# Early expert-network schedule: block order for networks 0 to 2, second-half input split moved to the vector engine, and router steps moved

A Trainium2 kernel in raw Bass, reviewed for correctness before it was run.

## The reference

~~~python
import numpy as np
import jax
import jax.numpy as jnp
def _softmax(x, axis=-1):
    return jax.nn.softmax(x, axis=axis)
def _gelu(x):
    return jax.nn.gelu(x, approximate=True)
def _silu(x):
    return jax.nn.silu(x)
def _sigmoid(x):
    return jax.nn.sigmoid(x)
def _layernorm(x, axis=-1, eps=1e-05):
    m = jnp.mean(x, axis=axis, keepdims=True)
    v = jnp.var(x, axis=axis, keepdims=True)
    return (x - m) / jnp.sqrt(v + eps)
def _scatter_add(tgt, idx, src, axis=0):
    return tgt.at[idx].add(src)
def _segment_sum(src, seg, n):
    return jax.ops.segment_sum(src, seg, n)
kernel_name = 'mk_xattn_ffn_d1_seqx_r8_0f091e'
def setup_inputs(seed: int=0):
    np.random.seed(seed)
    _w = jnp.asarray
    def _rec_inputs():
        import jax
        import jax.numpy as jnp
        _rk = jax.random.key(seed)
        x = 0.0002417 + 0.9998 * jax.random.normal(jax.random.fold_in(_rk, 1), (2, 512, 128), jnp.float32)
        _lenS = 512 - jax.random.randint(jax.random.fold_in(_rk, 7), (2,), 0, max(1, 512 // 4) + 1, jnp.int32)
        _lenS2 = 77 - jax.random.randint(jax.random.fold_in(_rk, 8), (2,), 0, max(1, 77 // 4) + 1, jnp.int32)
        _ctx_1024P = jax.random.normal(jax.random.fold_in(_rk, 11), (2, 16, 128), jnp.float32)
        _ctx_1024c = jax.random.dirichlet(jax.random.fold_in(_rk, 511), 0.3 * jnp.ones((16,), jnp.float32), (2, 77))
        _ctx_1024t = jnp.einsum('bsk,bkd->bsd', _ctx_1024c, _ctx_1024P)
        _ctx_1024t = _ctx_1024t * jax.lax.rsqrt(jnp.mean(jnp.square(_ctx_1024t)) + 1e-12) * 0.953939
        ctx_1024 = 7.22013e-05 + 1.00017 * (_ctx_1024t + 0.3 * jax.random.normal(jax.random.fold_in(_rk, 611), (2, 77, 128), jnp.float32))
        _validS = jnp.arange(512)[None, :] < _lenS[:, None]
        _validS2 = jnp.arange(77)[None, :] < _lenS2[:, None]
        _causal = jnp.tril(jnp.ones((512, 512), dtype=bool))
        mask_Bx1xSxS2_ik1 = jnp.where(jnp.broadcast_to(_validS2[:, None, None, :], (2, 1, 512, 77)), 1, 0).astype(jnp.int32)
        return (x, ctx_1024, mask_Bx1xSxS2_ik1)
    x, ctx_1024, mask_Bx1xSxS2_ik1 = _rec_inputs()
    def _L0_xattn_setup():
        import jax, jax.numpy as jnp
        import numpy as np
        EMBED = 128
        HEADS = 16
        HEAD_DIM = EMBED // HEADS
        B, S = (4, 256)
        key = jax.random.key(seed)
        ks = jax.random.split(key, 9)
        inp = {'values': jax.random.normal(ks[0], (B, S, EMBED), jnp.float32), 'keys': jax.random.normal(ks[1], (B, S, EMBED), jnp.float32), 'queries': jax.random.normal(ks[2], (B, S, EMBED), jnp.float32), 'mask': jax.random.randint(ks[3], (B, 1, S, S), 0, 2, jnp.int32), 'Wv': jax.random.normal(ks[4], (HEAD_DIM, HEAD_DIM), jnp.float32) / np.sqrt(HEAD_DIM), 'Wk': jax.random.normal(ks[5], (HEAD_DIM, HEAD_DIM), jnp.float32) / np.sqrt(HEAD_DIM), 'Wq': jax.random.normal(ks[6], (HEAD_DIM, HEAD_DIM), jnp.float32) / np.sqrt(HEAD_DIM), 'Wo': jax.random.normal(ks[7], (EMBED, EMBED), jnp.float32) / np.sqrt(EMBED), 'bo': jax.random.normal(ks[8], (EMBED,), jnp.float32) * 0.01}
        return inp
    _L0_xattn_all = _L0_xattn_setup()
    _L0_xattn_in = {k: v for k, v in _L0_xattn_all.items() if k in ('Wv', 'Wk', 'Wq', 'Wo', 'bo')}
    del _L0_xattn_all
    def _L0_ffn_setup():
        import jax, jax.numpy as jnp
        import numpy as np
        TOP_K = 2
        def _mlp(x, w_fc, w_proj):
            return jnp.square(jax.nn.relu(x @ w_fc.T)) @ w_proj.T
        key = jax.random.key(seed)
        ks = jax.random.split(key, 6)
        B, S, D, E = (4, 256, 128, 8)
        d_ff = 4 * D
        x = jax.random.normal(ks[0], (B, S, D), dtype=jnp.float32)
        router_w = jax.random.normal(ks[1], (E, D), dtype=jnp.float32) * 0.02
        w_fc = jax.random.normal(ks[2], (E, d_ff, D), dtype=jnp.float32) * 0.02
        w_proj = jax.random.normal(ks[3], (E, D, d_ff), dtype=jnp.float32) * 0.02
        shared_fc = jax.random.normal(ks[4], (d_ff, D), dtype=jnp.float32) * 0.02
        shared_proj = jax.random.normal(ks[5], (D, d_ff), dtype=jnp.float32) * 0.02
        return {'x': x, 'router_w': router_w, 'w_fc': w_fc, 'w_proj': w_proj, 'shared_fc': shared_fc, 'shared_proj': shared_proj}
    _L0_ffn_all = _L0_ffn_setup()
    _L0_ffn_in = {k: v for k, v in _L0_ffn_all.items() if k in ('router_w', 'w_fc', 'w_proj', 'shared_fc', 'shared_proj')}
    del _L0_ffn_all
    return {'x': x, 'ctx_1024': ctx_1024, 'mask_Bx1xSxS2_ik1': mask_Bx1xSxS2_ik1, 'L0_xattn_Wv': _L0_xattn_in['Wv'], 'L0_xattn_Wk': _L0_xattn_in['Wk'], 'L0_xattn_Wq': _L0_xattn_in['Wq'], 'L0_xattn_Wo': _L0_xattn_in['Wo'], 'L0_xattn_bo': _L0_xattn_in['bo'], 'L0_ffn_router_w': _L0_ffn_in['router_w'], 'L0_ffn_w_fc': _L0_ffn_in['w_fc'], 'L0_ffn_w_proj': _L0_ffn_in['w_proj'], 'L0_ffn_shared_fc': _L0_ffn_in['shared_fc'], 'L0_ffn_shared_proj': _L0_ffn_in['shared_proj']}
def reference(x, ctx_1024, mask_Bx1xSxS2_ik1, L0_xattn_Wv, L0_xattn_Wk, L0_xattn_Wq, L0_xattn_Wo, L0_xattn_bo, L0_ffn_router_w, L0_ffn_w_fc, L0_ffn_w_proj, L0_ffn_shared_fc, L0_ffn_shared_proj):
    import jax
    import jax.numpy as jnp
    def _L0_xattn_ref(values, keys, queries, mask, Wv, Wk, Wq, Wo, bo):
        import jax, jax.numpy as jnp
        import numpy as np
        EMBED = 128
        HEADS = 16
        HEAD_DIM = EMBED // HEADS
        B, S = (4, 256)
        N, q_len = (queries.shape[0], queries.shape[1])
        v_len, k_len = (values.shape[1], keys.shape[1])
        v = values.reshape(N, v_len, HEADS, HEAD_DIM)
        k = keys.reshape(N, k_len, HEADS, HEAD_DIM)
        q = queries.reshape(N, q_len, HEADS, HEAD_DIM)
        v = jnp.einsum('nlhd,ed->nlhe', v, Wv)
        k = jnp.einsum('nlhd,ed->nlhe', k, Wk)
        q = jnp.einsum('nlhd,ed->nlhe', q, Wq)
        energy = jnp.einsum('nqhd,nkhd->nhqk', q, k)
        energy = jnp.where(mask == 0, jnp.float32(-1e+20), energy)
        attention = jax.nn.softmax(energy / np.sqrt(EMBED).astype(np.float32), axis=3)
        out = jnp.einsum('nhql,nlhd->nqhd', attention, v).reshape(N, q_len, EMBED)
        return out @ Wo.T + bo
    def _L0_ffn_ref(x, router_w, w_fc, w_proj, shared_fc, shared_proj):
        import jax, jax.numpy as jnp
        import numpy as np
        TOP_K = 2
        def _mlp(x, w_fc, w_proj):
            return jnp.square(jax.nn.relu(x @ w_fc.T)) @ w_proj.T
        B, S, D = x.shape
        E = router_w.shape[0]
        T = B * S
        flat = x.reshape(T, D)
        logits = flat @ router_w.T
        probs = jax.nn.softmax(logits.astype(jnp.float32), axis=-1)
        topk_p, topk_i = jax.lax.top_k(probs, TOP_K)
        topk_w = (topk_p / jnp.maximum(topk_p.sum(-1, keepdims=True), 1e-09)).astype(flat.dtype)
        combine = jnp.zeros((T, E), dtype=flat.dtype)
        combine = combine.at[jnp.arange(T)[:, None], topk_i].add(topk_w)
        out = jnp.zeros_like(flat)
        for e in range(E):
            out = out + _mlp(flat, w_fc[e], w_proj[e]) * combine[:, e:e + 1]
        out = out + _mlp(flat, shared_fc, shared_proj)
        return out.reshape(B, S, D)
    x = x + _L0_xattn_ref(ctx_1024, ctx_1024, _layernorm(x, axis=-1), mask_Bx1xSxS2_ik1, L0_xattn_Wv, L0_xattn_Wk, L0_xattn_Wq, L0_xattn_Wo, L0_xattn_bo)
    x = x + _L0_ffn_ref(_layernorm(x, axis=-1), L0_ffn_router_w, L0_ffn_w_fc, L0_ffn_w_proj, L0_ffn_shared_fc, L0_ffn_shared_proj)
    return x
_drawn_inputs = setup_inputs
def setup_inputs(seed=0):
    import zlib
    import numpy as np
    out = dict(_drawn_inputs(seed))
    spreads = {}
    factors = {'L0_xattn_bo': 5.91,
     'L0_ffn_router_w': 3.577,
     'L0_ffn_w_fc': 3.433,
     'L0_ffn_w_proj': 3.087,
     'L0_ffn_shared_fc': 2.922}
    for name, (base, spread) in spreads.items():
        noise = np.random.default_rng([zlib.crc32(name.encode()), seed]).standard_normal(out[name].shape)
        drawn = base * np.exp(spread * noise) if base else spread * noise
        out[name] = jnp.asarray(drawn.astype(out[name].dtype))
    for name, factor in factors.items():
        out[name] = (out[name] * factor).astype(out[name].dtype)
    return out
~~~

## The kernel before

This version passed the check below.

Parts that the change does not touch are left out, as marked.

~~~python
from collections import namedtuple
from contextlib import ExitStack
import concourse.bass as bass
from concourse import mybir
F32 = mybir.dt.float32
F32R = mybir.dt.float32r
BF16 = mybir.dt.bfloat16
I32 = mybir.dt.int32
ALU = mybir.AluOpType
ACT = mybir.ActivationFunctionType
AX_X = mybir.AxisListType.X
P = 128
B, S, D = 2, 512, 128
NT = B * S // P
TB = S // P
H, HD = 16, 8
SK = 77
SKP = 80
UH = H // 2
JH = 4
NU = NT * 2
UPB = TB * 2
CH = UH * SKP // P
NE = 8
NN = NE + 1
FF = 512
FT = FF // P
BPN = B * FT
NB = NN * BPN
LAG = 6
LOOP = (4, 2)
TLAG = 3
PNR = 4
WARM = 9
EPS = 1e-5
MASKED = -1e20
SCALE = 1.0 / float(D) ** 0.5
SMALL = 3 * HD
Net = namedtuple("Net", "n half odd")
def net(n):
    return Net(n, n // 2, n % 2)
def following(m):
    return Net(m.n + 1, m.half + 1 if m.odd else m.half, 1 - m.odd)
def preceding(m):
    return Net(m.n - 1, m.half if m.odd else m.half - 1, 1 - m.odd)
def slot_of(m):
    return 1 - m.odd
def known(m):
    return isinstance(m.n, int)
UNITS = [(0, 0), (1, 0), (0, 1), (2, 0), (1, 1), (2, 1)] + [(n, h) for n in range(3, NN) for h in range(B)]
BLOCKS = [(net(n), h, f) for n, h in UNITS for f in range(FT)]
EARLY = 3 * BPN
def number(block):
    m, h, f = block
    if known(m):
        return UNITS.index((m.n, h)) * FT + f
    return BPN * m.n + FT * h + f
def back(block, d):
    m, h, f = block
    if known(m):
        return BLOCKS[number(block) - d]
    q = FT * h + f - d
    return (m, q // FT, q % FT) if q >= 0 else (preceding(m), (q + BPN) // FT, (q + BPN) % FT)
def place(block):
    m, h, f = block
    return number(block) % BPN if known(m) else FT * h + f
def on_pool(block):
    m, h, f = block
    return f == FT - 1 or (known(m) and BPN * m.n < EARLY and f == 1)
def low_count(block):
    m, h, f = block
    if known(m):
        return sum(on_pool(b) == on_pool(block) for b in BLOCKS[:number(block) + 1])
    early = EARLY // FT
    if on_pool(block):
        return early + 2 * m.n + h + 1
    return 3 * (2 * m.n + h) + f + 1 - early
def xs_number(m, h):
    return 2 * h + m.n - 1 if known(m) and m.n < 3 else 2 * (m.n - 1) + h
def xattn_moe(nc, x, ctx_t, mask, small, wo_r, bo, w_all, out):
    ctx = ExitStack()
    with ctx:
        def sb(name, shape, dt):
            return ctx.enter_context(nc.sbuf_tensor(name, shape, dt))
        def sem(name):
            return ctx.enter_context(nc.semaphore(name))
        root_dram = nc.dram_tensor("root_dram", (NE, B * S), F32).ap()
# ... lines 88 to 153 left out
        hid_r = sb("hid_r", [P, 2, S], F32)
        hid = sb("hid", [P, FT, S], F32)
        y_t = prob_t[:, 0, 0:B, :]
        y_out = xn
        ps = ctx.enter_context(nc.psum_tensor("ps", [P, 8, 512], F32))
        PROB_BANK = (4, 5)
        Y_BANK = (4, 5)
        PV_BANK, MISC_BANK = 6, 7
        ROOT_BANK = (6, 7)
        SPREAD_BANK = (5, 6)
        X_BANK = (6, 7, 4, 5)
# ... lines 165 to 183 left out
        pt_done, pt_read, pv_half, attn_read, proj_o = (sem(n) for n in (
            "pt_done", "pt_read", "pv_half", "attn_read", "proj_o"))
        x2_done, xt2_done, xn2_read, x2_hi_done, x2_lo_done = (sem(n) for n in (
            "x2_done", "xt2_done", "xn2_read", "x2_hi_done", "x2_lo_done"))
        logit_done, logit_read, rexp_done, top2_done, root_done, root_t_done, root_t_read = (
            sem(n) for n in ("logit_done", "logit_read", "rexp_done", "top2_done", "root_done",
# ... lines 190 to 195 left out
        hid_lo_pool_done = sem("hid_lo_pool_done")
        up_done, relu_done, square_done, hid_hi_done, hid_lo_done, down_done = (sem(n) for n in (
            "up_done", "relu_done", "square_done", "hid_hi_done", "hid_lo_done", "down_done"))
        y_read, y_t_done, y_ready = sem("y_read"), sem("y_t_done"), sem("y_ready")
        def at_least(eng, s, n):
            if not isinstance(n, int) or n > 0:
                eng.wait_ge(s, n)
        def heads_of(bank):
            return ps[:, bank, 0:JH * SK].rearrange("p (j k) -> p j k", k=SK)
        def wait_low(eng, b):
            eng.wait_ge(hid_lo_pool_done if on_pool(b) else hid_lo_done, low_count(b))
        def part_of(part):
            return slice(part * FF, (part + 1) * FF)
        UP, DOWN = 0, 1
        def split_weights(m):
            if known(m) and m.n == 2:
                return w_hi_2, w_lo_2
            return w_hi[:, slot_of(m), :], w_lo[:, slot_of(m), :]
        def split_input(m, h):
            if known(m) and (m.n == 0 or (m.n, h) == (1, 1)):
                return x2_hi[:, h if m.n == 0 else 0, :], x2_lo[:, h if m.n == 0 else 0, :]
            return xs_hi[:, h, :], xs_lo[:, h, :]
        def run_networks(eng, network):
            first, pairs = LOOP
            for n in range(3, first):
                network(net(n))
            with eng.Fori(0, pairs) as k:
                network(Net(2 * k + first, k + first // 2, 0))
                network(Net(2 * k + first + 1, k + first // 2, 1))
            for n in range(first + 2 * pairs, NN):
                network(net(n))
        block = ctx.enter_context(nc.Block())
        @block.sync
        def _(sp):
            x_v = x.rearrange("(t p) d -> p t d", p=P)
            sp.dma_start(x_sb[:, 0:TB, :], x_v[:, 0:TB, :]).then_inc(x_in[0], 16)
            sp.dma_start(ctx_sb[:, :], ctx_t).then_inc(ctx_in, 16)
            mask_v = mask.rearrange("(t p) k -> p t k", p=P)
            for b in range(B):
# ... lines 235 to 250 left out
            for n in range(4):
                load_w(net(n), UP)
                load_w(net(n), DOWN)
            for h in range(B):
                sp.wait_ge(root_t_read, h + 1)
# ... lines 256 to 258 left out
                for n in (2, 3):
                    load_root(net(n), h)
            for n in range(4, NN):
                load_w(net(n), UP)
                for h in range(B):
                    load_root(net(n), h)
                load_w(net(n), DOWN)
            out_v = out.rearrange("(t p) d -> p t d", p=P)
            for h in range(B):
# ... lines 268 to 272 left out
        def _(pool):
# ... lines 274 to 287 left out
            link(pool.memset(minus_half[:, :], -0.5))
            def root_inverse(i, which, g):
                pool.wait_ge(var_ready, i + 1)
                pool.tensor_tensor(rstd[:, which, g * TB:(g + 1) * TB], var_eps[:, which, g * TB:(g + 1) * TB],
# ... lines 292 to 317 left out
            def split_lo(m, part):
                at = part_of(part)
                hi, lo = split_weights(m)
                pool.wait_ge(w_hi_done[part], m.n + 1)
                pool.tensor_tensor(lo[:, at], w_raw[:, slot_of(m), at], hi[:, at].bitcast(F32),
                                   ALU.subtract).then_inc(w_lo_done[part], 1)
            def key_blocks_low(half):
                pool.wait_ge(kq_split, 2)
# ... lines 326 to 330 left out
            for k in range(NU):
# ... lines 332 to 345 left out
                if k in (8, 9, 10, 11):
                    split_lo(net((k - 8) // 2), k % 2)
                if k == 15:
                    root_inverse(2, 1, 0)
            def roots(b):
                pool.wait_ge(top2_done, b + 1)
# ... lines 352 to 356 left out
                pool.wait_ge(root_done, b + 1)
            def scale_x(m, h):
                pool.wait_ge(root_in[slot_of(m)][h], 16 * m.half)
                pool.wait_ge(xs_lo_done, xs_number(preceding(m), h) + 1)
                pool.tensor_tensor(xs[:, h, :], xn2_t[:, h, :], root_b[:, slot_of(m), h, :], ALU.mult)\
                    .then_inc(xs_done, 1)
            def hid_low(b):
                pool.wait_ge(hid_hi_done, number(b) + 1)
                pool.tensor_tensor(hid_lo[:, place(b), :], hid[:, b[2], :], hid_hi[:, place(b), :].bitcast(F32),
                                   ALU.subtract).then_inc(hid_lo_pool_done, 1)
            def x2_low(b):
                pool.wait_ge(x2_hi_done, b + 1)
                pool.tensor_tensor(x2_lo[:, b, :], xn2_t[:, b, :], x2_hi[:, b, :].bitcast(F32), ALU.subtract)\
                    .then_inc(x2_lo_done, 1)
            x2_low(0)
            split_lo(net(2), UP)
            split_lo(net(2), DOWN)
            roots(0)
            root_inverse(3, 1, 1)
            for i in range(1, EARLY - 1, 2):
                hid_low(BLOCKS[i])
                if i == 3:
                    scale_x(net(2), 0)
                    x2_low(1)
                if i == 9:
                    roots(1)
                if i == 15:
                    scale_x(net(2), 1)
                if i == 17:
                    scale_x(net(3), 0)
                if i == 19:
                    split_lo(net(3), UP)
            scale_x(net(3), 1)
            def network(m):
                last = known(m) and m.n == NN - 1
                early = known(m) and m.n == 3
                if not last:
                    scale_x(following(m), 0)
                if not early:
                    split_lo(m, DOWN)
                hid_low(back((m, 0, 0), 1))
                if early:
                    split_lo(m, DOWN)
                if not last:
                    split_lo(following(m), UP)
                    scale_x(following(m), 1)
                hid_low((m, 0, FT - 1))
            run_networks(pool, network)
            hid_low(BLOCKS[NB - 1])
        @block.scalar
        def _(act):
# ... lines 408 to 410 left out
            act.wait_ge(kv_done, 1)
            act.activation(k_t[:, :], ps[:, PROB_BANK[0], 0:B * SK], ACT.Copy).then_inc(kv_read, 1)
            act.activation(v_t[:, :, :].rearrange("p b k -> p (b k)"),
                           ps[:, PROB_BANK[0], 256:256 + B * SK], ACT.Copy).then_inc(kv_read, 1)
            for t in range(TB):
                act.wait_ge(xt_done, t + 1)
                act.activation(xn_hi[:, 0, t * P:(t + 1) * P], ps[:, X_BANK[t], 0:P], ACT.Copy)\
                    .then_inc(xn_hi_done, 1)
            def exps(k):
# ... lines 420 to 423 left out
            def read_transposed(k):
                b, half, qt = k // UPB, k % UPB // TB, k % TB
                if b > 0:
                    act.wait_ge(pv_half, half + 1)
                at = 0
                for i, cnt in enumerate((3, CH - 3)):
                    act.wait_ge(pt_done, 2 * k + i + 1)
                    act.activation(prob_t[:, half, at:at + cnt, qt * P:(qt + 1) * P],
                                   ps[:, PROB_BANK[i], 0:cnt * P].rearrange("p (c q) -> p c q", q=P),
                                   ACT.Copy).then_inc(pt_read, 1)
                    at += cnt
            def read_attn(b):
                act.wait_ge(pv_half, 2 * b + 2)
                if b > 0:
                    act.wait_ge(proj_o, b)
                act.activation(attn_t[:, :], ps[:, PV_BANK, :], ACT.Copy).then_inc(attn_read, 1)
            def read_xn2(b):
                act.wait_ge(xt2_done, TB * (b + 1))
                act.activation(xn2_t[:, b, :], ps[:, MISC_BANK, :], ACT.Copy).then_inc(xn2_read, 1)
                act.wait_ge(xn2_read, b + 1)
                act.activation(x2_hi[:, b, :], xn2_t[:, b, :], ACT.Copy).then_inc(x2_hi_done, 1)
            def split_hi(m, part):
                slot, at = slot_of(m), part_of(part)
                act.wait_ge(w_in[slot][part], 16 * (m.half + 1))
                if known(m) and m.n == 2:
                    act.wait_ge(score_done, NU)
                elif not known(m) or m.n > 2:
                    before = preceding(preceding(m))
                    act.wait_ge((up_done, down_done)[part], number((before, B - 1, FT - 1)) + 1)
                act.activation(split_weights(m)[0][:, at], w_raw[:, slot, at], ACT.Copy)\
                    .then_inc(w_hi_done[part], 1)
            def router_exp(b):
                act.wait_ge(logit_read, b + 1)
                act.activation(r_exp[:, b, :, :], r_exp[:, b, :, :], ACT.Exp).then_inc(rexp_done, 1)
            for k in range(NU + TLAG):
                if k == 15:
                    read_attn(0)
                if k < NU:
                    exps(k)
                if k == 6:
                    act.wait_ge(xt_done, NT)
                    act.activation(xn_hi[:, 1, :], ps[:, PV_BANK, :], ACT.Copy).then_inc(xn_hi_done, 1)
                if 3 <= k < 8:
                    r = k - 3
                    act.wait_ge(vt_done, r + 1)
                    act.activation(vblk[:, 4 * r:4 * r + 4, :],
                                   ps[:, MISC_BANK, :].rearrange("p (c q) -> p c q", q=P), ACT.Copy)\
                        .then_inc(vblk_ready, 1)
                if k >= TLAG:
                    read_transposed(k - TLAG)
                if k in (8, 9, 10, 11):
                    split_hi(net((k - 8) // 2), k % 2)
                if k in (16, 17):
                    split_hi(net(2), k % 2)
                if k == 18:
                    read_xn2(0)
            def relu(b):
                i, f = number(b), b[2]
                act.wait_ge(up_done, i + 1)
                at_least(act, square_done, i - 1)
                act.activation(hid_r[:, f % 2, :], ps[:, f, :], ACT.Relu).then_inc(relu_done, 1)
            def square(b):
                i, f = number(b), b[2]
                act.wait_ge(relu_done, i + 1)
                if not isinstance(i, int) or i >= FT:
                    wait_low(act, back(b, FT))
                act.activation(hid[:, f, :], hid_r[:, f % 2, :], ACT.Square).then_inc(square_done, 1)
            def read_root(b):
                act.wait_ge(root_t_done, b + 1)
                act.activation(root_t[:, b, :], ps[0:TB * NE, ROOT_BANK[b], 0:P], ACT.Copy).then_inc(root_t_read, 1)
            router_exp(0)
            read_attn(1)
            for i in range(EARLY):
                relu(BLOCKS[i])
                if i not in (0, 4, 8):
                    square(BLOCKS[i - 1])
                if i in (3, 7):
                    square(BLOCKS[i])
                if i == 3:
                    read_root(0)
                if i == 7:
                    read_xn2(1)
                    router_exp(1)
                if i == 15:
                    read_root(1)
                if i == 20:
                    split_hi(net(3), UP)
            def network(m):
                for h in range(B):
                    for f in range(FT):
                        relu((m, h, f))
                        square(back((m, h, f), 1))
                        if known(m) and m.n == 3 and (h, f) == (0, 3):
                            split_hi(m, DOWN)
                        if not (known(m) and m.n == NN - 1):
                            if (h, f) == (0, 1):
                                split_hi(following(m), UP)
                            if (h, f) == (B - 1, FT - 1):
                                split_hi(following(m), DOWN)
            run_networks(act, network)
            square(BLOCKS[NB - 1])
            for h in range(B):
                act.wait_ge(down_done, NB if h else NB - FT)
                act.activation(y_t[:, h, :], ps[:, Y_BANK[h], :], ACT.Copy).then_inc(y_read, 1)
        @block.vector
        def _(dve):
# ... lines 530 to 536 left out
            def layer_norm_stats(which, src, g):
# ... lines 538 to 543 left out
                dve.tensor_scalar(var_eps[:, which, g * TB:(g + 1) * TB], mv[:, which, g * TB:(g + 1) * TB, 1],
                                  EPS, None, ALU.add).then_inc(var_ready, 1)
            def layer_norm_apply(i, which, src, dst, g):
                dve.wait_ge(rstd_ready, i + 1)
                for t in range(g * TB, (g + 1) * TB):
                    dve.tensor_scalar(dst[:, t, :], src[:, t, :], mv[:, which, t, 0:1],
                                      rstd[:, which, t:t + 1], ALU.subtract, ALU.mult).then_inc(xn_ready, 1)
            dve.memset(warm[:, :], 0.0).then_inc(warm_ready, 1)
            dve.wait_ge(head_ready, 1)
# ... lines 553 to 564 left out
            dve.wait_ge(kq_split, 1)
            dve.tensor_tensor(kq_lo[:, :, :], kq, kq_hi[:, :, :].bitcast(F32), ALU.subtract).then_inc(kq_split, 1)
            def key_blocks(dst, src, b, half, ready):
                heads = slice(half * UH, half * UH + UH)
# ... lines 569 to 575 left out
            for t in range(TB):
                dve.wait_ge(xn_hi_done, t + 1)
                dve.tensor_tensor(xn_lo[:, 0, t * P:(t + 1) * P], ps[:, X_BANK[t], 0:P],
                                  xn_hi[:, 0, t * P:(t + 1) * P].bitcast(F32), ALU.subtract).then_inc(xn_lo_done, 1)
            def scores_max(k):
                dve.wait_ge(score_done, k + 1)
# ... lines 582 to 585 left out
            def scores_sub(k):
                dve.wait_ge(max_done, k + 1)
                at_least(dve, exp_done, k - 1)
                dve.tensor_tensor(s_sub[:, k % 2, :, :].rearrange("p (g j) k -> p g j k", j=JH),
                                  ps[:, 2 * (k % 2):2 * (k % 2) + 2, 0:JH * SK]
                                  .rearrange("p g (j k) -> p g j k", k=SK),
                                  s_max[:, k % 2, :].rearrange("p (g j) -> p g j", j=JH).unsqueeze(3)
                                  .broadcast_to([P, 2, JH, SK]), ALU.subtract).then_inc(sub_done, 1)
            def probs_sum(k):
                dve.wait_ge(exp_done, k + 1)
# ... lines 596 to 607 left out
            for k in range(NU + 1):
# ... lines 609 to 627 left out
                if k == 7:
                    dve.wait_ge(xn_hi_done, TB + 1)
                    dve.tensor_tensor(xn_lo[:, 1, :], ps[:, PV_BANK, :], xn_hi[:, 1, :].bitcast(F32),
                                      ALU.subtract).then_inc(xn_lo_done, 1)
                if k == 16:
                    residual(0)
                    layer_norm_stats(1, x2, 0)
                    layer_norm_apply(2, 1, x2, xn2, 0)
            def router_sub(b):
                dve.wait_ge(logit_done, b + 1)
                logits = ps[:, (MISC_BANK, PV_BANK)[b], 0:TB * NE].rearrange("p (t e) -> p t e", e=NE)
                link(dve.tensor_reduce(r_s[:, 0, :], logits, AX_X, ALU.max))
                dve.tensor_tensor(r_exp[:, b, :, :], logits,
                                  r_s[:, 0, :].unsqueeze(2).broadcast_to([P, TB, NE]), ALU.subtract)\
                    .then_inc(logit_read, 1)
            def over_experts(a):
                return a.unsqueeze(2).broadcast_to([P, TB, NE])
            order = prio[:, :].unsqueeze(1).broadcast_to([P, TB, NE])
            def router_first(b):
                dve.wait_ge(rexp_done, b + 1)
                link(dve.tensor_reduce(r_s[:, 0, :], r_exp[:, b, :, :], AX_X, ALU.add))
# ... lines 649 to 653 left out
                link(dve.tensor_reduce(r_s[:, 4, :], r_a[:, :, :], AX_X, ALU.max))
            def router_second(b):
                link(dve.tensor_tensor(r_sel[:, b, 0, :, :], r_a[:, :, :], over_experts(r_s[:, 4, :]), ALU.is_equal))
                link(dve.scalar_tensor_tensor(r_a[:, :, :], r_sel[:, b, 0, :, :], -2.0, r_p[:, :, :],
                                              ALU.mult, ALU.add))
                link(dve.tensor_reduce(r_s[:, 3, :], r_a[:, :, :], AX_X, ALU.max))
            def router_weight(b):
                step(dve.tensor_tensor(r_a[:, :, :], r_a[:, :, :], over_experts(r_s[:, 3, :]), ALU.is_equal))
                link(dve.tensor_tensor(r_s[:, 6, :], r_s[:, 2, :], r_s[:, 3, :], ALU.add))
                step(dve.tensor_tensor(r_a[:, :, :], r_a[:, :, :], order, ALU.mult))
                link(dve.tensor_scalar(r_s[:, 6, :], r_s[:, 6, :], 1e-9, None, ALU.max))
                step(dve.tensor_reduce(r_s[:, 5, :], r_a[:, :, :], AX_X, ALU.max))
                link(dve.reciprocal(r_s[:, 7, :], r_s[:, 6, :]))
                step(dve.tensor_tensor(r_sel[:, b, 1, :, :], r_a[:, :, :], over_experts(r_s[:, 5, :]), ALU.is_equal))
                dve.wait_ge(dve_step, steps[0])
                dve.tensor_tensor(r_w[:, b, :, :], r_s[:, 2:4, :],
                                  r_s[:, 7, :].unsqueeze(1).broadcast_to([P, 2, TB]), ALU.mult)\
                   .then_inc(top2_done, 1)
            def hid_high(b):
                i = number(b)
                dve.wait_ge(square_done, i + 1)
                at_least(dve, down_done, i - BPN + 1)
                dve.tensor_copy(hid_hi[:, place(b), :], hid[:, b[2], :]).then_inc(hid_hi_done, 1)
            def hid_low(b):
                dve.wait_ge(hid_hi_done, number(b) + 1)
                dve.tensor_tensor(hid_lo[:, place(b), :], hid[:, b[2], :], hid_hi[:, place(b), :].bitcast(F32),
                                  ALU.subtract).then_inc(hid_lo_done, 1)
            def split_xs(m, h):
                if known(m) and m.n == 1:
                    dve.wait_ge(xs_first_done, h + 1)
                else:
                    dve.wait_ge(xs_done, 2 * (m.n - 2) + h + 1)
                if known(m) and (m.n, h) == (1, 1):
                    dve.wait_ge(up_done, number((net(0), 0, FT - 1)) + 1)
                elif not (known(m) and (m.n == 1 or (m.n, h) == (2, 1))):
                    dve.wait_ge(up_done, number((preceding(m), h, FT - 1)) + 1)
                hi, lo = split_input(m, h)
                dve.tensor_copy(hi, xs[:, h, :]).then_inc(xs_hi_done, 1)
                dve.wait_ge(xs_hi_done, xs_number(m, h) + 1)
                dve.tensor_tensor(lo, xs[:, h, :], hi.bitcast(F32), ALU.subtract)\
                    .then_inc(xs_lo_done, 1)
            def scale_x_first(h):
                dve.wait_ge(spread_done, h + 1)
                dve.tensor_tensor(xs[:, h, :], xn2_t[:, h, :], ps[:, SPREAD_BANK[h], :], ALU.mult)\
                    .then_inc(xs_first_done, 1)
                split_xs(net(1), h)
            dve.wait_ge(const_ready, 1)
            router_sub(0)
            router_first(0)
            router_second(0)
            router_weight(0)
            residual(1)
            def hidden(b, prev):
                hid_high(b)
                if prev is not None and not on_pool(prev):
                    hid_low(prev)
            for i in range(EARLY):
                hidden(BLOCKS[i], BLOCKS[i - 1] if i else None)
                if i == 1:
                    scale_x_first(0)
                if i == 3:
                    layer_norm_stats(1, x2, 1)
                    layer_norm_apply(3, 1, x2, xn2, 1)
                if i == 7:
                    split_xs(net(2), 0)
                    router_sub(1)
                if i in (8, 9, 10):
                    (router_first, router_second, router_weight)[i - 8](1)
                if i == 14:
                    scale_x_first(1)
                if i == 17:
                    split_xs(net(2), 1)
                if i == 21:
                    split_xs(net(3), 0)
                if i == 23:
                    split_xs(net(3), 1)
            def network(m):
                for h in range(B):
                    for f in range(FT):
                        hidden((m, h, f), back((m, h, f), 1))
                        if f == FT - 1 and not (known(m) and m.n == NN - 1):
                            split_xs(following(m), h)
            run_networks(dve, network)
            for h in range(B):
                dve.wait_ge(y_t_done, h + 1)
                dve.tensor_tensor(y_out[:, h * TB:(h + 1) * TB, :],
                                  ps[:, (PV_BANK, MISC_BANK)[h], :].rearrange("p (t d) -> p t d", d=D),
                                  x2[:, h * TB:(h + 1) * TB, :], ALU.add).then_inc(y_ready, 1)
        @block.tensor
        def _(pe):
            def three(out_ap, w, wl, m, ml, start, stop):
                pe.matmul(out_ap, lhsT=w, rhs=m, start=start, stop=False)
                pe.matmul(out_ap, lhsT=w, rhs=ml, start=False, stop=False)
                return pe.matmul(out_ap, lhsT=wl, rhs=m, start=False, stop=stop)
            pe.wait_ge(warm_ready, 1)
            for _ in range(WARM):
# ... lines 750 to 752 left out
            def bd_of(i):
                return bd[:, i, :, :].rearrange("p h e -> p (h e)")
            pe.matmul(ps[:, PROB_BANK[0], 0:B * SK], lhsT=bd_of(0), rhs=ctx_sb[:, :], start=True, stop=True)
            pe.matmul(ps[:, PROB_BANK[0], 256:256 + B * SK], lhsT=bd_of(2), rhs=ctx_sb[:, :],
# ... lines 757 to 775 left out
            def scores(k):
                b, half, qt = k // UPB, k % UPB // TB, k % TB
                if k < TB:
                    pe.wait_ge(xn_lo_done, k + 1)
                if b == 0 and qt == 0:
                    pe.wait_ge(kblk_hi_ready, half + 1)
                    pe.wait_ge(kblk_lo_ready, half + 1)
# ... lines 783 to 822 left out
            def project_out(b):
                pe.wait_ge(attn_read, b + 1)
                if b == 0:
                    pe.wait_ge(wo_in, 16)
                    pe.wait_ge(vblk_ready, 5)
                else:
                    pe.wait_ge(logit_read, b)
                for t in range(TB):
                    last = pe.matmul(ps[:, MISC_BANK, t * P:(t + 1) * P], lhsT=attn_t[:, t * P:(t + 1) * P],
                                     rhs=wo_sb[:, 0:D], start=True, stop=True)
                last.then_inc(proj_o, 1)
# ... lines 834 to 836 left out
            for k in range(NU + TLAG):
# ... lines 838 to 841 left out
                if 3 <= k < 8:
# ... lines 843 to 851 left out
                    for j in range(4):
                        c = 4 * r + j
                        last = pe.transpose(ps[:, MISC_BANK, j * P:(j + 1) * P], flat[:, c * P:(c + 1) * P],
                                            ident[:, :])
                    last.then_inc(vt_done, 1)
# ... lines 857 to 865 left out
                    project_out(0)
                if k == 18:
                    pe.wait_ge(x2_done, 1)
                    transpose_x(2, xn2, 0, MISC_BANK, xt2_done)
            def logits(b):
                pe.wait_ge(xn2_read, b + 1)
                if b == 1:
                    pe.wait_ge(root_t_read, 1)
                for t in range(TB):
                    last = pe.matmul(ps[:, (MISC_BANK, PV_BANK)[b], t * NE:(t + 1) * NE], lhsT=xn2_t[:, b, t * P:(t + 1) * P],
                                     rhs=wo_sb[:, D:D + NE], start=True, stop=True)
                last.then_inc(logit_done, 1)
            def transpose_root(b):
                pe.wait_ge(root_done, b + 1)
                if b == 0:
                    pe.wait_ge(attn_read, 2)
                else:
                    pe.wait_ge(xn2_read, 2)
                pe.transpose(ps[0:TB * NE, ROOT_BANK[b], 0:P], root[:, b, :, :].rearrange("p t e -> p (t e)"),
                             ident[:, :]).then_inc(root_t_done, 1)
            def spread_root(b):
                if b == 0:
                    pe.wait_ge(pt_read, 2 * NU)
                else:
                    pe.wait_ge(logit_read, 2)
                pe.wait_ge(root_done, b + 1)
                for t in range(TB):
                    last = pe.transpose(ps[:, SPREAD_BANK[b], t * P:(t + 1) * P],
                                        root[:, b, t, 0:1].broadcast_to([P, P]), ident[:, :])
                last.then_inc(spread_done, 1)
            def up(b):
                m, h, f = b
                i = number(b)
                first = known(m) and m.n == 0
                if isinstance(i, int) and i < FT:
                    pe.wait_ge(sub_done, NU - 1 + f // 2)
                at_least(pe, relu_done, i - FT + 1)
                w_h, w_l = split_weights(m)
                if h == 0 and f == 0:
                    pe.wait_ge(w_lo_done[UP], m.n + 1)
                if f == 0:
                    if first:
                        pe.wait_ge(x2_lo_done, h + 1)
                    else:
                        pe.wait_ge(xs_lo_done, xs_number(m, h) + 1)
                hi, lo = split_input(m, h)
                w = slice(f * P, (f + 1) * P)
                three(ps[:, f, :], w_h[:, w], w_l[:, w], hi, lo, True, True)\
                    .then_inc(up_done, 1)
            def down(b):
                m, h, f = b
                at = place(b)
                w_h, w_l = split_weights(m)
                if known(m) and m.n == 0 and f == 0:
                    if h == 0:
                        pe.wait_ge(pt_read, 2 * NU)
                    else:
                        pe.wait_ge(xs_first_done, 1)
                if h == 0 and f == 0:
                    pe.wait_ge(w_lo_done[DOWN], m.n + 1)
                wait_low(pe, b)
                w = slice(FF + f * P, FF + (f + 1) * P)
                three(ps[:, Y_BANK[h], :], w_h[:, w], w_l[:, w], hid_hi[:, at, :], hid_lo[:, at, :],
                      known(m) and m.n == 0 and f == 0, known(m) and m.n == NN - 1 and f == FT - 1)\
                    .then_inc(down_done, 1)
            pv(1, CH)
            logits(0)
            for c in range(CH + 1, 2 * CH):
                pv(1, c)
            for i in range(EARLY):
                up(BLOCKS[i])
                if i == 1:
                    project_out(1)
                if i == 3:
                    spread_root(0)
                    transpose_root(0)
                    down(BLOCKS[0])
                if i in (4, 5):
                    down(BLOCKS[i - 3])
                if i == 7:
                    pe.wait_ge(x2_done, 2)
                    transpose_x(3, xn2, 1, MISC_BANK, xt2_done)
                    down(BLOCKS[3])
                    logits(1)
                if i >= 10:
                    down(BLOCKS[i - LAG])
                if i == 14:
                    spread_root(1)
                    transpose_root(1)
            def network(m):
                for h in range(B):
                    for f in range(FT):
                        up((m, h, f))
                        down(back((m, h, f), LAG))
            run_networks(pe, network)
            for b in BLOCKS[NB - LAG:]:
                down(b)
            for h in range(B):
                pe.wait_ge(y_read, h + 1)
                bank = (PV_BANK, MISC_BANK)[h]
                for t in range(TB):
                    last = pe.transpose(ps[:, bank, t * P:(t + 1) * P], y_t[:, h, t * P:(t + 1) * P], ident[:, :])
                last.then_inc(y_t_done, 1)
def kernel(x, ctx_1024, mask_Bx1xSxS2_ik1, L0_xattn_Wv, L0_xattn_Wk, L0_xattn_Wq, L0_xattn_Wo, L0_xattn_bo,
           L0_ffn_router_w, L0_ffn_w_fc, L0_ffn_w_proj, L0_ffn_shared_fc, L0_ffn_shared_proj):
    import numpy as np
    import concourse.bacc as bacc
    from concourse.bass_utils import run_bass_kernel_spmd
    up = np.concatenate([np.asarray(L0_ffn_shared_fc)[None], np.asarray(L0_ffn_w_fc)]).transpose(0, 2, 1)
    down = np.concatenate([np.asarray(L0_ffn_shared_proj)[None], np.asarray(L0_ffn_w_proj)])
    down = down.reshape(NN, D, FT, P).transpose(0, 3, 2, 1).reshape(NN, P, FF)
    arrays = {
        "x": np.asarray(x).reshape(B * S, D),
# ... lines 979 to 988 left out
    for name, a in arrays.items():
        arrays[name] = a = np.ascontiguousarray(a)
        args.append(nc.dram_tensor(name, a.shape, mybir.dt.from_np(a.dtype), kind="ExternalInput").ap())
    args.append(nc.dram_tensor("out", (B * S, D), F32, kind="ExternalOutput").ap())
    xattn_moe(nc, *args)
    r = run_bass_kernel_spmd(nc, [arrays], core_ids=[0])
    return r.results[0]["out"].reshape(B, S, D)
~~~

## The change

The change reorders the first six units so that networks 0, 1 and 2 run on the first half of the tokens before any of them runs on the second half. That gives the second half's layer norm, transpose and router chain more time before the tensor engine needs its results. Network 2 now takes its split input from the freed `x2_hi`/`x2_lo` slot 0. The split of the second half's normalised input moves from the scalar and pool engines to the vector engine, which reads the transposed tile straight from PSUM, and the router and root steps shift to match.

~~~diff
--- before.py
+++ after.py
@@ -46,9 +46,10 @@
 def slot_of(m):
     return 1 - m.odd
 def known(m):
     return isinstance(m.n, int)
-UNITS = [(0, 0), (1, 0), (0, 1), (2, 0), (1, 1), (2, 1)] + [(n, h) for n in range(3, NN) for h in range(B)]
+UNITS = [(n, h) for h in range(B) for n in range(3)] + \
+    [(n, h) for n in range(3, NN) for h in range(B)]
 BLOCKS = [(net(n), h, f) for n, h in UNITS for f in range(FT)]
 EARLY = 3 * BPN
 def number(block):
     m, h, f = block
@@ -211,10 +212,11 @@
             if known(m) and m.n == 2:
                 return w_hi_2, w_lo_2
             return w_hi[:, slot_of(m), :], w_lo[:, slot_of(m), :]
         def split_input(m, h):
-            if known(m) and (m.n == 0 or (m.n, h) == (1, 1)):
-                return x2_hi[:, h if m.n == 0 else 0, :], x2_lo[:, h if m.n == 0 else 0, :]
+            if known(m) and m.n in (0, 2):
+                at = h if m.n == 0 else 0
+                return x2_hi[:, at, :], x2_lo[:, at, :]
             return xs_hi[:, h, :], xs_lo[:, h, :]
         def run_networks(eng, network):
             first, pairs = LOOP
             for n in range(3, first):
@@ -371,14 +373,13 @@
             x2_low(0)
             split_lo(net(2), UP)
             split_lo(net(2), DOWN)
             roots(0)
-            root_inverse(3, 1, 1)
             for i in range(1, EARLY - 1, 2):
                 hid_low(BLOCKS[i])
                 if i == 3:
+                    root_inverse(3, 1, 1)
                     scale_x(net(2), 0)
-                    x2_low(1)
                 if i == 9:
                     roots(1)
                 if i == 15:
                     scale_x(net(2), 1)
@@ -439,10 +440,11 @@
                 act.activation(attn_t[:, :], ps[:, PV_BANK, :], ACT.Copy).then_inc(attn_read, 1)
             def read_xn2(b):
                 act.wait_ge(xt2_done, TB * (b + 1))
                 act.activation(xn2_t[:, b, :], ps[:, MISC_BANK, :], ACT.Copy).then_inc(xn2_read, 1)
-                act.wait_ge(xn2_read, b + 1)
-                act.activation(x2_hi[:, b, :], xn2_t[:, b, :], ACT.Copy).then_inc(x2_hi_done, 1)
+                if b == 0:
+                    act.wait_ge(xn2_read, b + 1)
+                    act.activation(x2_hi[:, b, :], xn2_t[:, b, :], ACT.Copy).then_inc(x2_hi_done, 1)
             def split_hi(m, part):
                 slot, at = slot_of(m), part_of(part)
                 act.wait_ge(w_in[slot][part], 16 * (m.half + 1))
                 if known(m) and m.n == 2:
@@ -494,16 +496,16 @@
             router_exp(0)
             read_attn(1)
             for i in range(EARLY):
                 relu(BLOCKS[i])
-                if i not in (0, 4, 8):
+                if i not in (0, FT):
                     square(BLOCKS[i - 1])
-                if i in (3, 7):
+                if i == FT - 1:
                     square(BLOCKS[i])
-                if i == 3:
                     read_root(0)
                 if i == 7:
                     read_xn2(1)
+                if i == 8:
                     router_exp(1)
                 if i == 15:
                     read_root(1)
                 if i == 20:
@@ -677,16 +679,24 @@
             def hid_low(b):
                 dve.wait_ge(hid_hi_done, number(b) + 1)
                 dve.tensor_tensor(hid_lo[:, place(b), :], hid[:, b[2], :], hid_hi[:, place(b), :].bitcast(F32),
                                   ALU.subtract).then_inc(hid_lo_done, 1)
+            def split_x2(b):
+                dve.wait_ge(xt2_done, TB * (b + 1))
+                dve.tensor_copy(x2_hi[:, b, :], ps[:, MISC_BANK, :]).then_inc(x2_hi_done, 1)
+                dve.wait_ge(x2_hi_done, b + 1)
+                dve.tensor_tensor(x2_lo[:, b, :], ps[:, MISC_BANK, :], x2_hi[:, b, :].bitcast(F32), ALU.subtract)\
+                    .then_inc(x2_lo_done, 1)
             def split_xs(m, h):
                 if known(m) and m.n == 1:
                     dve.wait_ge(xs_first_done, h + 1)
                 else:
                     dve.wait_ge(xs_done, 2 * (m.n - 2) + h + 1)
-                if known(m) and (m.n, h) == (1, 1):
-                    dve.wait_ge(up_done, number((net(0), 0, FT - 1)) + 1)
-                elif not (known(m) and (m.n == 1 or (m.n, h) == (2, 1))):
+                if known(m) and m.n == 2:
+                    dve.wait_ge(up_done, number((net(2 * h), 0, FT - 1)) + 1)
+                elif known(m) and m.n == 3:
+                    dve.wait_ge(up_done, number((net(1), h, FT - 1)) + 1)
+                elif not known(m) or m.n > 3:
                     dve.wait_ge(up_done, number((preceding(m), h, FT - 1)) + 1)
                 hi, lo = split_input(m, h)
                 dve.tensor_copy(hi, xs[:, h, :]).then_inc(xs_hi_done, 1)
                 dve.wait_ge(xs_hi_done, xs_number(m, h) + 1)
@@ -707,20 +717,27 @@
                 hid_high(b)
                 if prev is not None and not on_pool(prev):
                     hid_low(prev)
             for i in range(EARLY):
-                hidden(BLOCKS[i], BLOCKS[i - 1] if i else None)
+                if i == 1:
+                    hid_low(BLOCKS[0])
+                hidden(BLOCKS[i], BLOCKS[i - 1] if i > 1 else None)
                 if i == 1:
                     scale_x_first(0)
                 if i == 3:
                     layer_norm_stats(1, x2, 1)
                     layer_norm_apply(3, 1, x2, xn2, 1)
+                if i == 4:
+                    split_xs(net(2), 0)
+                if i == 6:
+                    split_x2(1)
+                    router_sub(1)
                 if i == 7:
-                    split_xs(net(2), 0)
-                    router_sub(1)
-                if i in (8, 9, 10):
-                    (router_first, router_second, router_weight)[i - 8](1)
-                if i == 14:
+                    router_first(1)
+                    router_second(1)
+                if i == 8:
+                    router_weight(1)
+                if i == 13:
                     scale_x_first(1)
                 if i == 17:
                     split_xs(net(2), 1)
                 if i == 21:
@@ -880,8 +897,9 @@
                 if b == 0:
                     pe.wait_ge(attn_read, 2)
                 else:
                     pe.wait_ge(xn2_read, 2)
+                    pe.wait_ge(x2_lo_done, 2)
                 pe.transpose(ps[0:TB * NE, ROOT_BANK[b], 0:P], root[:, b, :, :].rearrange("p t e -> p (t e)"),
                              ident[:, :]).then_inc(root_t_done, 1)
             def spread_root(b):
                 if b == 0:
@@ -945,12 +963,13 @@
                 if i == 7:
                     pe.wait_ge(x2_done, 2)
                     transpose_x(3, xn2, 1, MISC_BANK, xt2_done)
                     down(BLOCKS[3])
+                if i == 8:
                     logits(1)
                 if i >= 10:
                     down(BLOCKS[i - LAG])
-                if i == 14:
+                if i == 13:
                     spread_root(1)
                     transpose_root(1)
             def network(m):
                 for h in range(B):
~~~

## The check

The check is the build for the chip, then a run in the instruction-level simulator with its race detector on. The run must end, and the outputs must be finite and agree with the reference within bounds. The ways it can end:

A. it passes
B. a data race: two accesses to the same memory (SBUF, PSUM or DRAM) that nothing orders, a PSUM bank conflict among them
C. a semaphore race: a wait that different increments can meet, or an increment or clear that is not ordered with a wait and can change what the wait sees
D. deadlock or hang: instructions wait on each other for ever, whether the build finds the cycle, the simulator stops, or the run times out
E. NaN or inf turns up in an output or on the way
F. wrong values: finite, but they differ from the reference by more than the check allows
G. a read of memory that was never written or still holds another tile's data, or an access out of bounds
H. the build refuses the kernel: no space, an operand or instruction that the hardware rules do not allow, or a check of the builder such as low-precision accumulation
I. the chip stops the program with an error

## The review, before the run

**Block order and counts (safe).**
- Blocks 0-11 are now (0,0), (1,0), (2,0) and 12-23 are (0,1), (1,1), (2,1). From n = 3 on, `number` still equals 8n + 4h + f, so the loop formulas hold.
- `f` is still i % 4, so `back(b, FT)`, `place` and the odd/even pool split keep their meaning.
- Vector still issues `hid_low` in the order 0, 2, 4, ..., and block 0 is issued once, because `i > 1` drops the second call.
- `Y_BANK[1]` still starts with (0,1), now block 12, behind `xs_first_done >= 1`.

**Reuse of the split inputs (safe).**
- (2,0) overwrites `x2_hi[:, 0]` after `up_done >= 4`. (2,1) overwrites it after `up_done >= 12`.
- (3,0) overwrites `xs_hi[:, 0]` after 8, and (3,1) overwrites `xs_hi[:, 1]` after 20. These match the last readers.
- `split_xs` keeps the order (1,0), (2,0), (1,1), (2,1), (3,0), (3,1), so `xs_number` gives 0 to 5 as before. `xs_done` waits are 1 to 4, in pool's order.
- Network 3's weights replace network 1's after `up_done`/`down_done >= 20`, which is still right.

**Deadlock (none found).**
- Vector's i = 3 layer norm needs pool's `root_inverse(3, 1, 1)`. Pool reaches it after `hid_low(BLOCKS[3])`, which needs only `hid_high(3)`, already issued.
- `split_xs(net(2), 0)` at i = 4 needs `scale_x(net(2), 0)`, whose root DMA follows `read_root(0)` at scalar i = 3.
- `split_x2(1)` at vector i = 6 needs the transposes at tensor i = 7. These need `relu_done >= 4`, `x2_done >= 2` and the layer norm already applied.
- `router_sub(1)` needs `logits(1)` at tensor i = 8, behind `up(8)`, which needs `xs_lo_done >= 2` from vector i = 4.
- Scalar runs `router_exp(1)` after `square(7)`, so vector's `hid_high(7)` and `router_first(1)` are both served.
- `spread_root(1)` at i = 13 needs pool's `roots(1)`, which needs only vector i = 8 and 9.

**Shared semaphores (safe).** `x2_hi_done` is raised by scalar and then vector, `x2_lo_done` by pool and then vector. The second increment follows `hid_high(6)`, hence `up(0)`, hence the first increments and the waits for 1.

**Operands and numerics (safe).** The subtraction in `split_x2` has one PSUM input and one SBUF input. It computes the same high and low parts as before. The wait on `x2_hi_done` orders its read after the copy.

**PSUM bank 7 (least trusted).** `transpose_x(3, xn2, 1, MISC_BANK, xt2_done)` fills the bank, and two engines now read it:
- Scalar, in `read_xn2(1)`: `act.wait_ge(xt2_done, TB * (b + 1))`, then an activation over `ps[:, MISC_BANK, :]`.
- Vector, in `split_x2(1)`: `dve.wait_ge(xt2_done, TB * (b + 1))`, then a copy and a subtraction over the same 128 x 512 region.

Both wait for `xt2_done >= 8` and nothing else. Neither `xn2_read` nor `x2_lo_done` stands between the two readers. The new `pe.wait_ge(x2_lo_done, 2)` protects only the later overwrite by `transpose_root(1)`.

Vector makes two passes over the bank. Scalar has only `relu(7)` and `square(6)` in front of its read, so an overlap is likely.

The Trainium skill's page "PSUM — Partial Sum Buffer" says any two different engines on one bank and quadrant must be ordered, a scalar read against a vector read included. It reports that colliding reads raise an error and mostly return wrong data.

Elsewhere in the code shown, the kernel keeps this order. Vector reads `X_BANK[t]` and `PV_BANK` only after `xn_hi_done`, that is, after scalar's read. The old version had only scalar read bank 7 here.

No bytes are written by either access, so a detector that ignores read pairs would pass the kernel. That is the main doubt. Making `split_x2` wait for `xn2_read >= b + 1` would close it.

Chances: A 0.37, B 0.55, C 0.02, D 0.02, E 0.005, F 0.015, G 0.01, H 0.005, I 0.005.

Forecast: B.

## The result

The version failed with a data race.

~~~text
PsumBankConflict: PSUM bank conflict (core 0): DVE READ(ps) and the earlier Activation READ(ps) both use PSUM bank 7, partitions 0-31, and nothing orders them: the earlier instruction is Activation instruction #89 and engine DVE is only synchronized with Activation instructions through #88. Two engines may not access one 2048-byte PSUM bank within the same 32-partition quadrant at the same time, reads included and whether or not their bytes overlap (here partitions 0-127 on Activation and 0-127 on DVE): the bank is one single-ported RAM per partition and the hardware does not arbitrate. On trn2 the NEFF runs to completion and NRT reports TRAINIUM_NC_ERROR_TYPE_PSUM_COLLISION (NRT_EXEC_COMPLETED_WITH_ERR, code 1004), a colliding read can return corrupted data and a colliding Activation or DVE write is mostly dropped; measured for every pairing of a PE write, an Activation read or write and a DVE read or write in one block, clean across quadrants and across banks. Order the two with a semaphore wait, or put them on different banks. (neuron-cc's scheduler fences such pairs, in a pass concourse does not run; Tile serializes the accesses to each PSUM bank.)
Prior Instruction I-599 : ACT Activation wait:S[xt2_done]>=8 out=[dt.float32@xn2_t_set+512:[[1024, 128], [1, 512]]] in=[dt.float32@ps_set+3584:[[4096, 128], [1, 512]], 0, 1, 0] func=ActivationFunctionType.Copy  update:S[xn2_read]++1
Current Instruction I-1369 : DVE TensorCopy wait:S[xt2_done]>=8 out=[dt.float32r@x2_hi_set+512:[[1024, 128], [1, 512]]] in=[dt.float32@ps_set+3584:[[4096, 128], [1, 512]]]  update:S[x2_hi_done]++1
~~~

## The repair

A later version passed the same check. Against the failing version:

~~~diff
--- before.py
+++ after.py
@@ -675,22 +675,22 @@
                 i = number(b)
                 dve.wait_ge(square_done, i + 1)
                 at_least(dve, down_done, i - BPN + 1)
                 dve.tensor_copy(hid_hi[:, place(b), :], hid[:, b[2], :]).then_inc(hid_hi_done, 1)
             def hid_low(b):
                 dve.wait_ge(hid_hi_done, number(b) + 1)
                 dve.tensor_tensor(hid_lo[:, place(b), :], hid[:, b[2], :], hid_hi[:, place(b), :].bitcast(F32),
                                   ALU.subtract).then_inc(hid_lo_done, 1)
             def split_x2(b):
-                dve.wait_ge(xt2_done, TB * (b + 1))
-                dve.tensor_copy(x2_hi[:, b, :], ps[:, MISC_BANK, :]).then_inc(x2_hi_done, 1)
+                dve.wait_ge(xn2_read, b + 1)
+                dve.tensor_copy(x2_hi[:, b, :], xn2_t[:, b, :]).then_inc(x2_hi_done, 1)
                 dve.wait_ge(x2_hi_done, b + 1)
-                dve.tensor_tensor(x2_lo[:, b, :], ps[:, MISC_BANK, :], x2_hi[:, b, :].bitcast(F32), ALU.subtract)\
+                dve.tensor_tensor(x2_lo[:, b, :], xn2_t[:, b, :], x2_hi[:, b, :].bitcast(F32), ALU.subtract)\
                     .then_inc(x2_lo_done, 1)
             def split_xs(m, h):
                 if known(m) and m.n == 1:
                     dve.wait_ge(xs_first_done, h + 1)
                 else:
                     dve.wait_ge(xs_done, 2 * (m.n - 2) + h + 1)
                 if known(m) and m.n == 2:
                     dve.wait_ge(up_done, number((net(2 * h), 0, FT - 1)) + 1)
                 elif known(m) and m.n == 3:
@@ -892,19 +892,18 @@
                     last = pe.matmul(ps[:, (MISC_BANK, PV_BANK)[b], t * NE:(t + 1) * NE], lhsT=xn2_t[:, b, t * P:(t + 1) * P],
                                      rhs=wo_sb[:, D:D + NE], start=True, stop=True)
                 last.then_inc(logit_done, 1)
             def transpose_root(b):
                 pe.wait_ge(root_done, b + 1)
                 if b == 0:
                     pe.wait_ge(attn_read, 2)
                 else:
                     pe.wait_ge(xn2_read, 2)
-                    pe.wait_ge(x2_lo_done, 2)
                 pe.transpose(ps[0:TB * NE, ROOT_BANK[b], 0:P], root[:, b, :, :].rearrange("p t e -> p (t e)"),
                              ident[:, :]).then_inc(root_t_done, 1)
             def spread_root(b):
                 if b == 0:
                     pe.wait_ge(pt_read, 2 * NU)
                 else:
                     pe.wait_ge(logit_read, 2)
                 pe.wait_ge(root_done, b + 1)
                 for t in range(TB):
~~~

## Which parts matter

Each of these was run through the same check:

- only the part of the repair at lines 684 to 687 (from `dve.wait_ge(xt2_done, TB * (b + 1))`) of the failing version: passed the check
- only the part of the repair at lines 901 to 901 (from `pe.wait_ge(x2_lo_done, 2)`) of the failing version: failed with a data race, as before

## Why

The fault is in the new `split_x2`, called as `split_x2(1)` at vector trip i = 6. It opens with `dve.wait_ge(xt2_done, TB * (b + 1))` and then reads `ps[:, MISC_BANK, :]` twice, in a copy and in a subtraction. On scalar, `read_xn2(1)` opens with `act.wait_ge(xt2_done, TB * (b + 1))` and reads the same region. `MISC_BANK` is 7 and TB is 4, so both engines wait for `xt2_done` to reach 8. The tensor engine's transposes are ordered before both reads, but neither reader is ordered against the other.

The order already present stops one scalar instruction short.
- Scalar issues one square at each of trips 1 and 2, two at trip 3, none at trip 4, and one at each of trips 5, 6 and 7. `square(BLOCKS[6])` at trip 7 is therefore the seventh increment of `square_done`.
- At trip 7 the copy in `read_xn2(1)` comes directly after that square.
- On vector, `hid_high(BLOCKS[6])` waits for `square_done` of 7 just before `split_x2(1)`. Block 5 is on pool, so no `hid_low` stands between them.

Vector thus knows that scalar has finished `square(6)` and nothing later. This agrees with the message: the earlier access is Activation instruction #89, and vector "is only synchronized with Activation instructions through #88". In the other direction, the scalar copy waits only for `xt2_done`, so it is not held until vector has finished. The two printed instructions, I-599 and I-1369, both carry `wait:S[xt2_done]>=8` and both read `ps` at element offset 3584, which is 7 x 512.

The old version had no such pair here. Scalar read bank 7 once into `xn2_t`, and both halves of the split were made from `xn2_t` in SBUF.

The repair at lines 684 to 687 makes `split_x2` wait for `xn2_read` and take both of its inputs from `xn2_t[:, b, :]`. This takes these two vector accesses off bank 7 altogether, and the wait orders the reads of `xn2_t` after scalar has written it. That is a cure and not a silencing, since the conflicting access no longer exists. The run of this part alone passed, so it is sufficient.

Removing `pe.wait_ge(x2_lo_done, 2)` has nothing to do with the failure. Run alone, it failed with the same race. The wait was there to keep `transpose_root(1)` from overwriting bank 7 while `split_x2` read it, but `up(BLOCKS[12])`, one tensor trip earlier, already waits for `x2_lo_done` of 2. Once vector no longer reads that bank there, scalar's read is the one to protect, and `pe.wait_ge(xn2_read, 2)` does so. The full repair passed without the extra wait.

A smaller change would keep the PSUM reads and only replace the first wait by `xn2_read >= b + 1`. It would put both vector reads after scalar's read, with the tensor engine's `x2_lo_done` wait kept. That is not run.

The evidence does not settle whether the two reads overlapped in simulated time, or whether any output would have been wrong. The checker objects to the missing order. The subtraction in `split_x2` has no order against the scalar read either, but the message names only the copy.

## On a chip

Yes, if the two reads overlap in time, which no run here shows, though the same `xt2_done` count releases both. The Trainium skill's page "PSUM — Partial Sum Buffer" reports that overlapping ScalarE and VectorE reads of one bank and quadrant raise PSUM_COLLISION (status 1004) and mostly return wrong data; the tool's message gives the same error and says that a colliding read can return corrupted data. Here that could put wrong values in `xn2_t`, `x2_hi` or `x2_lo`.

## The review in hindsight

The forecast was right, and the deciding step was to list every reader of bank 7 after the transposes: "Both wait for `xt2_done >= 8` and nothing else. Neither `xn2_read` nor `x2_lo_done` stands between the two readers." It proposed waiting on `xn2_read`, which is also the wait the repair uses.

There is one real gap. An order between engines can come from an earlier wait on the same engine, and the review did not close that route. Vector had already waited for `square_done` of 7 in `hid_high(BLOCKS[6])`. Counting the squares shows that this covers scalar exactly through `square(6)`, the instruction before the copy. That count would have closed this route; the review named the semaphores that were missing and added that an overlap was likely.

Its 0.37 on a pass rested mainly on the doubt that the checker might ignore read pairs. The message says "reads included", and the PSUM page it cited describes read against read as a collision.

## What to carry to other kernels

When work moves to another engine and starts to read PSUM, list every engine that reads or writes that bank and find the wait that orders each pair, read against read included. When two readers wait on the same producer's semaphore, that wait orders them after the producer but not against each other. Count which instruction of the other engine the last earlier wait covers, because that order can stop one instruction short. If an SBUF copy of the data already exists, reading it after its completion semaphore avoids the shared bank.
